# A change to a kernel

A Trainium2 kernel in Tile for eight cores. Each change is traced through the code before it is run; then its result is given, and at the end why.

## The inputs

From the reference program:

~~~python
kernel_name = 'mk_prb_d1_jaxref_r8_17d8d5'
_drawn_inputs = setup_float32
def setup_float32(seed: int=0):
    np.random.seed(seed)
    _w = jnp.asarray
    def _L0_attn_setup():
        import jax, jax.numpy as jnp
        import numpy as np
        D_MODEL = 128
        NUM_HEADS = 16
        D_HEAD = 64
        N_CTX = 256
        BATCH = 4
        NEG_INF = -10000000000.0
        key = jax.random.key(0)
        k1, k2, k3, k4, k5 = jax.random.split(key, 5)
        s = 1.0 / np.sqrt(D_MODEL).astype(np.float32)
        x = jax.random.normal(k1, (BATCH, N_CTX, D_MODEL), dtype=jnp.float32)
        W_K = jax.random.normal(k2, (NUM_HEADS, D_HEAD, D_MODEL), dtype=jnp.float32) * s
        W_Q = jax.random.normal(k3, (NUM_HEADS, D_HEAD, D_MODEL), dtype=jnp.float32) * s
        W_V = jax.random.normal(k4, (NUM_HEADS, D_HEAD, D_MODEL), dtype=jnp.float32) * s
        W_O = jax.random.normal(k5, (D_MODEL, NUM_HEADS * D_HEAD), dtype=jnp.float32) * s
        return {'x': x, 'W_K': W_K, 'W_Q': W_Q, 'W_V': W_V, 'W_O': W_O}
    _L0_attn_in = _L0_attn_setup()
    def _L0_ffn_setup():
        import jax, jax.numpy as jnp
        import numpy as np
        NUM_EXPERTS_TOTAL = 9
        TOP_K = 2
        key = jax.random.key(0)
        k0, k1, k2, k3, k4 = jax.random.split(key, 5)
        B, S, H, I = (2, 256, 128, 352)
        E = NUM_EXPERTS_TOTAL
        x = jax.random.normal(k0, (B, S, H), dtype=jnp.float32)
        Wr = jax.random.normal(k1, (H, E), dtype=jnp.float32) * 0.02
        Wg = jax.random.normal(k2, (E, H, I), dtype=jnp.float32) * 0.02
        Wu = jax.random.normal(k3, (E, H, I), dtype=jnp.float32) * 0.02
        Wd = jax.random.normal(k4, (E, I, H), dtype=jnp.float32) * 0.02
        return {'x': x, 'Wr': Wr, 'Wg': Wg, 'Wu': Wu, 'Wd': Wd}
    _L0_ffn_in = _L0_ffn_setup()
    _d = {'L0_attn_x': _L0_attn_in['x'], 'L0_attn_W_K': _L0_attn_in['W_K'], 'L0_attn_W_Q': _L0_attn_in['W_Q'], 'L0_attn_W_V': _L0_attn_in['W_V'], 'L0_attn_W_O': _L0_attn_in['W_O'], 'L0_ffn_Wr': _L0_ffn_in['Wr'], 'L0_ffn_Wg': _L0_ffn_in['Wg'], 'L0_ffn_Wu': _L0_ffn_in['Wu'], 'L0_ffn_Wd': _L0_ffn_in['Wd']}
    _x0 = _d['L0_attn_x']
    _d['L0_attn_x'] = jax.random.normal(jax.random.fold_in(jax.random.key(0), 1), (2, 1024, 128), dtype=_x0.dtype)
    del _x0
    return _d
def setup_float32(seed=0):
    import zlib
    import numpy as np
    out = dict(_drawn_inputs(seed))
    spreads = {}
    factors = {'L0_ffn_Wr': 8.0, 'L0_ffn_Wg': 8.0, 'L0_ffn_Wu': 8.0, 'L0_ffn_Wd': 8.0}
    for name, (base, spread) in spreads.items():
        noise = np.random.default_rng([zlib.crc32(name.encode()), seed]).standard_normal(out[name].shape)
        drawn = base * np.exp(spread * noise) if base else spread * noise
        out[name] = jnp.asarray(drawn.astype(out[name].dtype))
    for name, factor in factors.items():
        out[name] = (out[name] * factor).astype(out[name].dtype)
    return out
def setup_inputs():
    return {k: jnp.asarray(v).astype(jnp.bfloat16) for k, v in setup_float32(0).items()}
~~~

## The kernel

This version passes the check below.

~~~python
from contextlib import ExitStack
from concourse import bass, mybir
from concourse.libnrt import (
    PhysicalAddress,
    get_dma_mask_from_physical,
    logical_to_physical_core_id,
)
F32 = mybir.dt.float32
BF = mybir.dt.bfloat16
I32 = mybir.dt.int32
U32 = mybir.dt.uint32
AF = mybir.ActivationFunctionType
ALU = mybir.AluOpType
AX = mybir.AxisListType
ET = mybir.EngineType
CORES = 8
GROUP = 4
NE = 9
INTER = 352
N_PRE = 2
LAG = 2
DEPTH = 3
SCORE_BOUND4 = 236.0
def input_shard_spec():
    heads = ("core_b", "hbm")
    return {
        "L0_attn_x": ("core_a", None, None),
        "L0_attn_W_K": (heads, None, None),
        "L0_attn_W_Q": (heads, None, None),
        "L0_attn_W_V": (heads, None, None),
        "L0_attn_W_O": (None, heads),
    }
def _engines(src, dst, want, taken):
    free = get_dma_mask_from_physical(src, dst) & ~taken
    mine = [e for e in range(16) if free >> e & 1][:want]
    assert len(mine) == want
    return sum(1 << e for e in mine)
def _chip(arm):
    rank = arm.logical % CORES
    base = arm.logical - rank
    phys = [
        logical_to_physical_core_id((base + k) % 128, arm.node_id_4, trn_type="TRN2")
        for k in range(CORES)
    ]
    assert phys[rank] == arm.pa.phys
    return rank, phys
def kernel(tc, ins, outs):
    with tc.manual_schedule(engines={ET.PE, ET.Activation, ET.DVE, ET.Pool}):
        _body(tc, ins, outs)
def _body(tc, ins, outs):
    nc = tc.nc
    x, wk, wq, wv, wo = (ins["L0_attn_" + k] for k in ("x", "W_K", "W_Q", "W_V", "W_O"))
    wr, wg, wu, wd = (ins["L0_ffn_" + k] for k in ("Wr", "Wg", "Wu", "Wd"))
    out = outs[0]
    units = [("p", e, None) for e in range(NE)] + [
        ("q", e, e + 1 if e + 1 < NE else None) for e in range(0, NE, 2)
    ]
    cw_d = nc.dram_tensor("cw_d", [NE, 256], BF)
    with (
        tc.sbuf_pool(name="cst", bufs=1) as cst,
        tc.sbuf_pool(name="wrk", bufs=3) as wrk,
        tc.sbuf_pool(name="ptp", bufs=5) as ptp,
        tc.collective(
            replica_groups=[list(range(CORES))],
            shared_outs=[
                (recv := cst.tile([128, GROUP, 256], BF, name="recv"))[:],
                (gath := cst.tile([128, CORES, 256], BF, name="gath"))[:],
            ],
            sems=2,
        ) as cc,
        tc.psum_pool(name="ps_z", bufs=2) as ps_z,
    ):
        phase = ExitStack()
        ps_s = phase.enter_context(tc.psum_pool(name="ps_s", bufs=2))
        ps_m = phase.enter_context(tc.psum_pool(name="ps_m", bufs=2))
        xs = cst.tile([128, 8, 128], BF, name="xs")
        xflat = x[0]
        wqs = cst.tile([128, 2, 128], BF, name="wqs")
        wks = cst.tile([128, 2, 128], BF, name="wks")
        wvs = cst.tile([128, 2, 128], BF, name="wvs")
        wos = cst.tile([128, 256], BF, name="wos")
        def load_x(eng, h):
            eng.dma_start(
                out=xs[:, 4 * h : 4 * h + 4, :],
                in_=xflat[512 * h : 512 * h + 512, :].rearrange("(p t) d -> p t d", p=128),
            )
        def load_w(eng, s, w):
            eng.dma_start(out=s[:], in_=w.rearrange("(i j) h d -> (j h) i d", j=2))
        load_x(nc.sync, 0)
        load_w(nc.scalar, wqs, wq)
        load_w(nc.sync, wks, wk)
        load_x(nc.scalar, 1)
        load_w(nc.sync, wvs, wv)
        nc.sync.dma_start(out=wos[:], in_=wo[:, :])
        pid = nc.sync.partition_id()
        xm = cst.tile([128, 2, 128], BF, name="xm")
        nc.sync.dma_start(
            out=xm[:],
            in_=xflat[bass.ds((pid % GROUP) * 256, 256), :].rearrange("(p t) d -> p t d", p=128),
        )
        wrs = cst.tile([128, NE], BF, name="wrs")
        nc.sync.dma_start(out=wrs[:], in_=wr[:, :])
        wgs = cst.tile([128, NE, INTER], BF, name="wgs")
        nc.sync.dma_start(out=wgs[:], in_=wg.rearrange("e d i -> d e i"))
        wus = cst.tile([128, NE, INTER], BF, name="wus")
        nc.sync.dma_start(out=wus[:], in_=wu.rearrange("e d i -> d e i"))
        wds = cst.tile([128, NE, 3, 128], BF, name="wds")
        nc.sync.dma_start(
            out=wds[:, :, 0:2, :], in_=wd[:, 0:256, :].rearrange("e (p c) h -> p e c h", c=2)
        )
        nc.sync.dma_start(
            out=wds[0:96, :, 2, :], in_=wd[:, 256:352, :].rearrange("e p h -> p e h")
        )
        nc.scalar.preload_act_table_set("natural_log_exp_and_others")
        wtile = cst.tile([128, 512], BF, name="wtile")
        nc.vector.memset(wtile[:], 0.0)
        cwp = cst.tile([128, 2, 128], BF, name="cwp")
        nc.vector.memset(cwp[:], 0.0)
        ident = cst.tile([128, 128], BF, name="ident")
        nc.gpsimd.memset(ident[:], 1.0)
        nc.gpsimd.affine_select(
            out=ident[:], in_=ident[:], pattern=[[1, 128]], compare_op=ALU.is_equal,
            fill=0.0, base=0, channel_multiplier=-1,
        )
        eps = cst.tile([128, 1], F32, name="eps")
        nc.gpsimd.memset(eps[:], 1e-5)
        ones_b = cst.tile([128, 128], BF, name="ones_b")
        nc.gpsimd.memset(ones_b[:], 1.0 / 128.0)
        ones_f = cst.tile([128, 1], F32, name="ones_f")
        nc.gpsimd.memset(ones_f[:], 1.0)
        vaug = cst.tile([128, 8, 4, 65], BF, name="vaug")
        nc.gpsimd.memset(vaug[:, :, :, 64:65], 1.0)
        iota9 = cst.tile([128, NE], F32, name="iota9")
        nc.gpsimd.iota(iota9[:], pattern=[[1, NE]], base=0, channel_multiplier=0,
                       allow_small_or_imprecise_dtypes=True)
        def warm(n, size=512):
            wp = ps_z.tile([128, 512], F32, name="z")
            for _ in range(n):
                nc.tensor.matmul(wp[:, 0:size], lhsT=wtile[:, 0:128], rhs=wtile[:, 0:size], start=True, stop=True)
        wqkT = cst.tile([128, 2, 2, 128], BF, name="wqkT")
        wvoT = cst.tile([128, 2, 2, 128], BF, name="wvoT")
        wvT, woT = wvoT[:, 0], wvoT[:, 1]
        xnT = cst.tile([128, 1024], BF, name="xnT")
        st = cst.tile([128, 10, 6], F32, name="st")
        mv = cst.tile([128, 10, 2], F32, name="mv")
        rstd = cst.tile([128, 10], F32, name="rstd")
        xn = cst.tile([128, 8, 128], BF, name="xn")
        QT = cst.tile([128, 2, 1024], BF, name="QT")
        KT = cst.tile([128, 2, 1024], BF, name="KT")
        def stats(src, k0, k1, base):
            for t in range(k0, k1):
                nc.vector.bn_stats(st[:, t, :], src[:, t - base, :])
        def aggr(k0, k1):
            for t in range(k0, k1):
                nc.vector.bn_aggr(mv[:, t, :], st[:, t, :])
        def inv_std(k0, k1):
            nc.scalar.activation(rstd[:, k0:k1], mv[:, k0:k1, 1], AF.Ln, bias=eps[:])
            nc.scalar.activation(rstd[:, k0:k1], rstd[:, k0:k1], AF.Exp, scale=-0.5)
        def normed(eng, dst, src, k):
            eng.tensor_scalar(
                out=dst, in0=src, scalar1=mv[:, k, 0:1], scalar2=rstd[:, k : k + 1],
                op0=ALU.subtract, op1=ALU.mult,
            )
        def project(h, i, qk, eng, head=0, again=0):
            cols = slice(512 * h, 512 * h + 512)
            pp = ps_m.tile([128, 512], F32, name="m")
            for _ in range(1 + again):
                nc.tensor.matmul(pp[:], lhsT=wqkT[:, qk, i, :], rhs=xnT[:, cols], start=True, stop=True)
            dst = (QT, KT)[qk]
            if head:
                copy(eng, dst[:, i, 512 * h : 512 * h + head], pp[:, 0:head])
            copy(eng, dst[:, i, 512 * h + head : 512 * h + 512], pp[:, head:512])
        def copy(eng, dst, src):
            if eng is nc.scalar:
                eng.copy(dst, src)
            else:
                eng.tensor_copy(dst, src)
        def values(kb, eng, again=0):
            pp = ps_m.tile([128, 2, 256], F32, name="m")
            for u in [0] * again + [0, 1]:
                nc.tensor.matmul(
                    pp[:, u, :], lhsT=xnT[:, 128 * (kb + u) : 128 * (kb + u) + 128],
                    rhs=wvT.rearrange("p a b -> p (a b)"), start=True, stop=True,
                )
            copy(eng, vaug[:, kb : kb + 2, :, 0:64], pp[:].rearrange("p u (h d) -> p u h d", d=64))
        warm(4)
        pw = ps_m.tile([128, 2, 2, 128], F32, name="m")
        for k, w in enumerate((wqs, wks)):
            for i in range(2):
                nc.tensor.matmul(pw[:, k, i, :], lhsT=w[:, i, :], rhs=ident[:], start=True, stop=True)
            if k == 0:
                warm(2, 128)
        mm = ps_s.tile([128, 2, 512], F32, name="s")
        for i in range(2):
            for j in range(2):
                r = slice(64 * j, 64 * j + 64)
                nc.tensor.matmul(mm[:, j, 128 * i : 128 * i + 128], lhsT=wqs[r, i, :], rhs=wks[r, i, :],
                                 start=True, stop=True)
        stats(xs, 0, 4, 0)
        aggr(0, 4)
        inv_std(0, 4)
        nc.scalar.copy(wqkT[:], pw[:])
        mb = cst.tile([128, 2, 256], BF, name="mb")
        nc.scalar.copy(mb[:], mm[:, :, 0:256])
        stats(xs, 4, 7, 0)
        warm(2)
        warm(1, 256)
        pv = ps_m.tile([128, 2, 2, 128], F32, name="m")
        for i in range(2):
            nc.tensor.matmul(pv[:, 0, i, :], lhsT=wvs[:, i, :], rhs=ident[:], start=True, stop=True)
        for i in range(2):
            nc.tensor.matmul(pv[:, 1, i, :], lhsT=wos[:, 128 * i : 128 * i + 128], rhs=ident[:],
                             start=True, stop=True)
        normed(nc.gpsimd, xn[:, 3, :], xs[:, 3, :], 3)
        for t in range(3):
            normed(nc.vector, xn[:, t, :], xs[:, t, :], t)
        stats(xs, 7, 8, 0)
        aggr(4, 8)
        pts = [ps_z.tile([128, 256], F32, name="z") for _ in range(2)]
        for t in range(4):
            for u in range(2):
                nc.tensor.matmul(pts[u][:].rearrange("d (p t) -> d t p", t=4)[:, t, :], lhsT=xn[:, t, :],
                                 rhs=ident[:, 64 * u : 64 * u + 64], start=True, stop=True)
        nc.scalar.copy(xnT[:, 0:256], pts[0][:])
        nc.vector.tensor_copy(xnT[:, 256:512], pts[1][:])
        inv_std(4, 8)
        nc.vector.tensor_copy(wvoT[:], pv[:])
        for t in range(4, 6):
            normed(nc.gpsimd, xn[:, t, :], xs[:, t, :], t)
        project(0, 0, 0, nc.scalar)
        project(0, 0, 1, nc.vector, 128)
        for t in range(6, 8):
            normed(nc.vector, xn[:, t, :], xs[:, t, :], t)
        gg = ps_z.tile([128, 512], F32, name="z")
        for k in range(4):
            m_h = mb[:, k % 2, 128 * (k // 2) : 128 * (k // 2) + 128]
            nc.tensor.matmul(gg[:, 128 * k : 128 * k + 128], lhsT=m_h, rhs=m_h, start=True, stop=True)
        stats(xm, 8, 10, 8)
        aggr(8, 10)
        gsb = cst.tile([128, 512], BF, name="gsb")
        nc.vector.tensor_copy(gsb[:], gg[:])
        warm(1)
        zn = cst.tile([128, 8, 256], BF, name="zn")
        zT = cst.tile([128, 2, 1024], BF, name="zT")
        op = cst.tile([128, GROUP, 2, 128], BF, name="op")
        def project_a(c):
            pt = ps_m.tile([128, 2, 256], BF, name="m")
            for u in range(2):
                for i in range(2):
                    nc.tensor.transpose(pt[:, i, 128 * u : 128 * u + 128],
                                        zn[:, 2 * c + u, 128 * i : 128 * i + 128], ident[:])
            nc.vector.tensor_copy(zT[:, :, 256 * c : 256 * c + 256], pt[:])
        def project_b(c):
            po = ps_m.tile([128, 2, 128], F32, name="m")
            for t in range(2):
                for i in range(2):
                    nc.tensor.matmul(
                        po[:, t, :],
                        lhsT=zT[:, i, 256 * c : 256 * c + 256].rearrange("h (p t) -> h t p", t=2)[:, t, :],
                        rhs=woT[:, i, :], start=i == 0, stop=i == 1,
                    )
            nc.vector.tensor_copy(op[:, c, :, :], po[:])
        def scores(qg, hp, kb):
            q0 = max(512 * qg, 128 * kb)
            n = 512 * qg + 512 - q0
            sp = ps_s.tile([128, 2, 512], F32, name="s")
            for j in range(2):
                r = slice(64 * j, 64 * j + 64)
                nc.tensor.matmul(sp[:, j, 0:n], lhsT=KT[r, hp, 128 * kb : 128 * kb + 128],
                                 rhs=QT[r, hp, q0 : q0 + n], start=True, stop=True)
            pt = ptp.tile([128, 2, 512], BF, name="pt")
            nc.scalar.activation(pt[:, :, 0:n], sp[:, :, 0:n], AF.Exp, scale=0.125)
            if 128 * kb >= 512 * qg:
                nc.gpsimd.affine_select(
                    out=pt[:, :, 0:128], in_=pt[:, :, 0:128], pattern=[[0, 2], [1, 128]],
                    compare_op=ALU.is_ge, fill=0.0, base=0, channel_multiplier=-1,
                )
            return pt, q0
        zps = {}
        def weigh(qg, hp, kb, pt, q0):
            if kb == 0:
                zps[qg, hp] = [ps_z.tile([128, 2, 2, 65], F32, name="z") for _ in range(2)]
            zp = zps[qg, hp]
            for qt in range(q0 // 128, 4 * qg + 4):
                w = qt - 4 * qg
                for j in range(2):
                    nc.tensor.matmul(
                        zp[w // 2][:, w % 2, j, :],
                        lhsT=pt[:, j, 128 * qt - q0 : 128 * qt - q0 + 128],
                        rhs=vaug[:, kb, 2 * hp + j, :],
                        start=kb == 0 and w % 2 == 0 and j == 0,
                        stop=kb == qt and w % 2 == 1 and j == 1,
                        skip_group_check=True,
                    )
            if kb >= 4 * qg and kb % 2:
                v = kb % 4 // 2
                rs = wrk.tile([128, 2, 2, 1], F32, name="rs")
                nc.vector.reciprocal(rs[:], zp[v][:, :, :, 64:65])
                qt = 4 * qg + 2 * v
                nc.vector.tensor_tensor(
                    out=zn[:, qt : qt + 2, 128 * hp : 128 * hp + 128].rearrange("p a (j d) -> p a j d", d=64),
                    in0=zp[v][:, :, :, 0:64],
                    in1=rs[:].to_broadcast([128, 2, 2, 64]),
                    op=ALU.mult,
                )
        okf = cst.tile([1, 4], F32, name="okf")
        oki = cst.tile([1, 1], I32, name="oki")
        g4 = cst.tile([128, 4], F32, name="g4")
        gsq = cst.tile([128, 512], BF, name="gsq")
        def bound0():
            nc.vector.tensor_tensor(out=gsq[:], in0=gsb[:], in1=gsb[:], op=ALU.mult)
            nc.vector.tensor_reduce(out=g4[:], in_=gsq[:].rearrange("p (k c) -> p k c", k=4), axis=AX.X, op=ALU.add)
        def bound():
            g1 = ps_m.tile([128, 512], F32, name="m")
            nc.tensor.matmul(g1[0:1, 0:4], lhsT=ones_f[:], rhs=g4[:], start=True, stop=True)
            nc.vector.tensor_scalar(out=okf[:], in0=g1[0:1, 0:4], scalar1=SCORE_BOUND4, scalar2=None, op0=ALU.is_le)
            nc.vector.tensor_reduce(out=oki[:], in_=okf[:], axis=AX.X, op=ALU.min)
        def second_half():
            pt = ps_m.tile([128, 512], F32, name="m")
            for t in range(4):
                nc.tensor.matmul(pt[:].rearrange("d (p t) -> d t p", t=4)[:, t, :], lhsT=xn[:, 4 + t, :], rhs=ident[:],
                             start=True, stop=True)
            nc.vector.tensor_copy(xnT[:, 512:1024], pt[:])
        xmT = cst.tile([128, 2, 128], BF, name="xmT")
        wrh = cst.tile([128, 2, NE], BF, name="wrh")
        wrc = cst.tile([128, NE], F32, name="wrc")
        lg = cst.tile([128, 2, NE], F32, name="lg")
        mx = cst.tile([128, 2, 8], F32, name="mx")
        ix = cst.tile([128, 2, 8], U32, name="ix")
        ixf = cst.tile([128, 2, 2], F32, name="ixf")
        dl = cst.tile([128, 2, 1], F32, name="dl")
        w2 = cst.tile([128, 2, 2], F32, name="w2")
        ex = cst.tile([128, 2, 1], F32, name="ex")
        den = cst.tile([128, 2, 1], F32, name="den")
        cw = cst.tile([128, 2, NE], F32, name="cw")
        c2 = cst.tile([128, 2, NE], F32, name="c2")
        xnm = cst.tile([128, 2, 128], BF, name="xnm")
        xmn = cst.tile([128, 256], BF, name="xmn")
        cwT = cst.tile([128, 256], BF, name="cwT")
        cwb = cst.tile([128, NE, 256], BF, name="cwb")
        xe = cst.tile([128, NE, 256], BF, name="xe")
        def center():
            mu = ps_m.tile([128, NE], F32, name="m")
            nc.tensor.matmul(mu[:], lhsT=ones_b[:], rhs=wrs[:], start=True, stop=True)
            nc.vector.tensor_tensor(out=wrc[:], in0=wrs[:], in1=mu[:], op=ALU.subtract)
        def route0():
            pt = ps_m.tile([128, 2, 128], BF, name="m")
            for t in range(2):
                nc.tensor.transpose(pt[:, t, :], xm[:, t, :], ident[:])
            nc.vector.tensor_copy(wrh[:, 0, :], wrc[:])
            nc.vector.tensor_copy(xmT[:], pt[:])
            nc.vector.tensor_tensor(out=wrh[:, 1, :], in0=wrc[:], in1=wrh[:, 0, :], op=ALU.subtract)
        def route1b():
            for t in range(2):
                normed(nc.vector, xnm[:, t, :], xm[:, t, :], 8 + t)
        def route1():
            lp = ps_m.tile([128, 2, NE], F32, name="m")
            for t in range(2):
                for k in range(2):
                    nc.tensor.matmul(lp[:, t, :], lhsT=xmT[:, t, :], rhs=wrh[:, k, :], start=k == 0, stop=k == 1)
            nc.vector.tensor_copy(lg[:], lp[:])
        def route2():
            for t in range(2):
                nc.vector.max(mx[:, t, :], lg[:, t, :])
            for t in range(2):
                nc.vector.max_index(ix[:, t, :], mx[:, t, :], lg[:, t, :])
            nc.vector.tensor_sub(dl[:], mx[:, :, 1:2], mx[:, :, 0:1])
            nc.vector.tensor_copy(ixf[:], ix[:, :, 0:2])
            nc.vector.tensor_mul(dl[:], dl[:], rstd[:, 8:10].rearrange("p (t o) -> p t o", o=1))
            nc.scalar.activation(ex[:], dl[:], AF.Exp)
        def route2b():
            nc.vector.tensor_scalar(out=den[:], in0=ex[:], scalar1=1.0, scalar2=None, op0=ALU.add)
            nc.vector.reciprocal(w2[:, :, 0:1], den[:])
            nc.vector.tensor_mul(w2[:, :, 1:2], ex[:], w2[:, :, 0:1])
            for t in range(2):
                for k, dst in ((0, cw), (1, c2)):
                    nc.gpsimd.tensor_scalar(out=dst[:, t, :], in0=iota9[:], scalar1=ixf[:, t, k : k + 1],
                                            scalar2=w2[:, t, k : k + 1], op0=ALU.is_equal, op1=ALU.mult)
            nc.gpsimd.tensor_add(cwp[:, :, 0:NE], cw[:], c2[:])
        def route3():
            pt = ps_m.tile([128, 2, 128], BF, name="m")
            for t in range(2):
                nc.tensor.transpose(pt[:, t, :], xnm[:, t, :], ident[:])
            nc.vector.tensor_copy(xmn[:], pt[:].rearrange("p a b -> p (a b)"))
        def route4():
            pt = ps_m.tile([128, 2, 128], BF, name="m")
            for t in range(2):
                nc.tensor.transpose(pt[:, t, :], cwp[:, t, :], ident[:])
            nc.vector.tensor_copy(cwT[0:NE, :], pt[0:NE].rearrange("p a b -> p (a b)"))
            nc.sync.dma_start(out=cw_d[:, :], in_=cwT[0:NE, :])
            nc.sync.dma_start(
                out=cwb[:], in_=cw_d[:, :].rearrange("(o e) t -> o e t", o=1).to_broadcast([128, NE, 256])
            )
        def gated(e0, e1):
            nc.gpsimd.tensor_tensor(
                out=xe[:, e0:e1, :], in0=cwb[:, e0:e1, :],
                in1=xmn[:].rearrange("p (o t) -> p o t", o=1).to_broadcast([128, e1 - e0, 256]), op=ALU.mult,
            )
        def cols(w, e, c):
            if c == 2:
                return w[:, e, 256:352]
            return w[:, e, 0:256].rearrange("d (p c) -> d c p", c=2)[:, c, :]
        def members(unit):
            kind, a, b = unit
            if kind == "p":
                return 128, [(a, 0), (a, 1)]
            return 96, [(a, 2)] + ([(b, 2)] if b is not None else [])
        def first(dst, unit, w, rhs):
            rows, mem = members(unit)
            for k, (e, c) in enumerate(mem):
                nc.tensor.matmul(dst[0:rows, 256 * k : 256 * k + 256], lhsT=cols(w, e, c), rhs=rhs(e),
                                 start=True, stop=True)
            return rows, 256 * len(mem)
        up = {}
        def upward(n_u):
            rows, mem = members(units[n_u])
            pu = ps_m.tile([128, 512], F32, name="m")
            _, n = first(pu, units[n_u], wus, lambda e: xmn[:])
            us = cst.tile([128, 512], BF, name="us%d" % n_u)
            e0, e1 = mem[0][0], mem[-1][0]
            if e0 == e1 and len(mem) == 2:
                g = cwb[0:rows, e0 : e0 + 1, :].to_broadcast([rows, 2, 256])
            else:
                g = cwb[0:rows, e0 : e1 + 1, :]
            nc.vector.tensor_tensor(
                out=us[0:rows, 0:n].rearrange("p (k t) -> p k t", t=256),
                in0=pu[0:rows, 0:n].rearrange("p (k t) -> p k t", t=256), in1=g, op=ALU.mult,
            )
            up[n_u] = us
        S, V = nc.scalar, nc.vector
        fill = {
            0: [lambda: values(0, V, 2), second_half],
            1: [lambda: values(2, S, 1), lambda: project(1, 0, 0, V, 0, 1)],
            2: [lambda: inv_std(8, 10), center],
            3: [route0, bound0],
            4: [route1],
            5: [route2, lambda: project(1, 0, 1, V)],
            6: [route2b, lambda: values(4, V)],
            7: [lambda: values(6, V)],
            8: [route1b, route4],
            9: [lambda: project(0, 1, 0, V), bound],
            10: [lambda: project(0, 1, 1, V)],
            11: [route3],
            13: [lambda: project(1, 1, 0, V), lambda: gated(1, 2)],
            14: [lambda: upward(9)],
            16: [lambda: project(1, 1, 1, V), lambda: gated(2, 4)],
            17: [lambda: project_a(0), lambda: gated(4, 6)],
            18: [lambda: project_b(0), lambda: upward(10), lambda: gated(6, 8)],
            19: [lambda: project_a(1), lambda: upward(11), lambda: gated(8, 9)],
            20: [lambda: project_b(1), lambda: upward(12)],
            21: [lambda: upward(13)],
            22: [lambda: upward(0)],
        }
        steps = [(qg, hp, kb) for hp in range(2) for qg in range(2) for kb in range(4 * qg + 4)]
        live = []
        for k, s in enumerate(steps):
            live.append(s + scores(*s))
            late = len(live) > LAG and 0 < live[0][2] < 4 * live[0][0]
            if late:
                weigh(*live.pop(0))
            for f in fill.get(k - 1, []):
                f()
            if len(live) > LAG:
                weigh(*live.pop(0))
        hid = {}
        order = [0, 9, 1, 10, 2, 11, 3, 12, 4, 13, 5, 6, 7, 8]
        def hidden(n_u, bank):
            unit = units[n_u]
            pg = bank()
            u_ap = up[n_u] if n_u in up else bank()
            rows, n = first(pg, unit, wgs, lambda e: xmn[:])
            if n_u not in up:
                first(u_ap, unit, wus, lambda e: xe[:, e, :])
            gs = wrk.tile([128, 512], BF, name="gs")
            nc.scalar.activation(gs[0:rows, 0:n], pg[0:rows, 0:n], AF.Silu)
            hid[n_u] = rows, n, gs, u_ap
        def mult(n_u):
            rows, n, gs, u_ap = hid[n_u]
            hs = cst.tile([128, 512], BF, name="hs%d" % n_u)
            nc.vector.tensor_tensor(out=hs[0:rows, 0:n], in0=gs[0:rows, 0:n], in1=u_ap[0:rows, 0:n], op=ALU.mult)
            hid[n_u] = hs
        def s_bank():
            return ps_s.tile([128, 512], F32, name="s")
        weigh(*live.pop(0))
        hidden(order[0], s_bank)
        weigh(*live.pop(0))
        project_a(2)
        hidden(order[1], s_bank)
        project_a(3)
        project_b(2)
        mult(order[0])
        project_b(3)
        mult(order[1])
        warm(3)
        ok = nc.values_load(oki[0:1, 0:1], min_val=0, max_val=1)
        with tc.If(ok < 1):
            causal = cst.tile([128, 1920], F32, name="causal")
            nc.gpsimd.memset(causal[:], 3.0e38)
            nc.gpsimd.affine_select(
                out=causal[:], in_=causal[:], pattern=[[-1, 1920]], compare_op=ALU.is_ge,
                fill=-3.0e38, base=896, channel_multiplier=1,
            )
            with tc.For_i(0, 8, 1) as qt:
                qc = cst.tile([128, 2, 128], BF, name="qc")
                nc.vector.tensor_copy(qc[:], QT[:, :, bass.ds(qt * 128, 128)])
                for hh in range(4):
                    r = slice(64 * (hh % 2), 64 * (hh % 2) + 64)
                    sp = ps_s.tile([128, 1024], F32, name="s")
                    for k0 in range(0, 1024, 512):
                        nc.tensor.matmul(sp[:, k0 : k0 + 512], lhsT=qc[r, hh // 2, :],
                                         rhs=KT[r, hh // 2, k0 : k0 + 512], start=True, stop=True)
                    sc = cst.tile([128, 1024], F32, name="sc")
                    nc.vector.tensor_tensor(out=sc[:], in0=sp[:], in1=causal[:, bass.ds(qt * (-128) + 896, 1024)], op=ALU.min)
                    mxr = cst.tile([128, 1], F32, name="mxr")
                    nc.vector.reduce_max(mxr[:], sc[:], axis=AX.X)
                    nc.vector.tensor_scalar(out=sc[:], in0=sc[:], scalar1=mxr[:], scalar2=-3.0e38,
                                            op0=ALU.subtract, op1=ALU.max)
                    pb = cst.tile([128, 1024], BF, name="pb")
                    rsum = cst.tile([128, 1], F32, name="rsum")
                    nc.scalar.activation(pb[:], sc[:], AF.Exp, scale=0.125, accum_out=rsum[:])
                    rin = cst.tile([128, 1], F32, name="rin")
                    nc.vector.reciprocal(rin[:], rsum[:])
                    pT = cst.tile([128, 8, 128], BF, name="pT")
                    tp = ps_m.tile([128, 8, 128], BF, name="m")
                    for kb in range(8):
                        nc.tensor.transpose(tp[:, kb, :], pb[:, 128 * kb : 128 * kb + 128], ident[:])
                    nc.vector.tensor_copy(pT[:], tp[:])
                    zz = ps_z.tile([128, 64], F32, name="z")
                    for kb in range(8):
                        nc.tensor.matmul(zz[:], lhsT=pT[:, kb, :], rhs=vaug[:, kb, hh, 0:64],
                                         start=kb == 0, stop=kb == 7)
                    nc.vector.tensor_scalar(out=zn[:, bass.ds(qt, 1), 64 * hh : 64 * hh + 64],
                                            in0=zz[:].rearrange("p (o d) -> p o d", o=1), scalar1=rin[:],
                                            scalar2=None, op0=ALU.mult)
            for c in range(GROUP):
                project_a(c)
                project_b(c)
            nc.scalar.preload_act_table_set("silu_and_others")
        for arm in tc.SwitchCoreId([ET.Pool], n=512):
            rank, phys = _chip(arm)
            b = rank // GROUP
            taken, sends = 0, []
            for c in range(GROUP):
                dst = phys[GROUP * b + c]
                m = _engines(phys[rank], dst, 4, taken)
                taken |= m
                pa = PhysicalAddress.from_phys(dst)
                sends.append(bass.RemoteDMATransfer(
                    dma_engine_mask=m, srcs=[op[:, c, :, :].rearrange("p t d -> p (t d)")],
                    dsts=[bass.Dst(recv[:, rank % GROUP, :], rid=arm.pa.rid, pnc=pa.pnc, write_sem=cc.sems[0].sem)],
                ))
            cc.remote_dma_fused(sends)
        cc.wait_inc(cc.sems[0], 16, acquire=[recv[:]])
        phase.close()
        with tc.psum_pool(name="ps_g", bufs=6) as ps_g:
            acc = ps_z.tile([128, 2, 128], F32, name="z")
            racc = cst.tile([128, 2, 128], F32, name="racc")
            rows2 = racc[:].rearrange("p t d -> p (t d)")
            nc.gpsimd.tensor_add(rows2, recv[:, 0, :], recv[:, 1, :])
            nc.gpsimd.tensor_add(rows2, rows2, recv[:, 2, :])
            nc.gpsimd.tensor_add(rows2, rows2, recv[:, 3, :])
            nc.gpsimd.tensor_add(racc[:], racc[:], xm[:])
            def g_bank():
                return ps_g.tile([128, 512], F32, name="g")
            def down(idx):
                rows, mem = members(units[order[idx]])
                hs = hid[order[idx]]
                for k, (e, c) in enumerate(mem):
                    for t in range(2):
                        nc.tensor.matmul(
                            acc[:, t, :], lhsT=hs[0:rows, 256 * k + 128 * t : 256 * k + 128 * t + 128],
                            rhs=wds[0:rows, e, c, :], start=idx == 0 and k == 0 and t == 0,
                            stop=idx == len(order) - 1 and k == len(mem) - 1, skip_group_check=True,
                        )
            for k in range(N_PRE, len(order)):
                hidden(order[k], g_bank)
                if k > N_PRE:
                    mult(order[k - 1])
                if k >= DEPTH:
                    down(k - DEPTH)
            mult(order[-1])
            for k in range(len(order) - DEPTH, len(order)):
                down(k)
            res = cst.tile([128, 256], BF, name="res")
            nc.vector.tensor_tensor(out=res[:].rearrange("p (t d) -> p t d", t=2), in0=acc[:], in1=racc[:], op=ALU.add)
        for arm in tc.SwitchCoreId([ET.Pool, ET.SP], n=512):
            rank, phys = _chip(arm)
            masks = [get_dma_mask_from_physical(p, phys[0]) for p in phys]
            pa = PhysicalAddress.from_phys(phys[0])
            cc.remote_dma(gath[:, rank, :], res[:], remote_sem=cc.sems[1], pid=pa.pnc,
                          routing_id=arm.pa.rid, dma_engine_mask=masks[rank])
            if rank == 0:
                cc.wait_inc(cc.sems[1], sum(bin(m).count("1") for m in masks), acquire=[gath[:]])
                nc.sync.dma_start(
                    out=out.rearrange("b (c p t) d -> p (b c) (t d)", c=GROUP, t=2), in_=gath[:]
                )
~~~

## The check

Each version is built for the chip and then run in the instruction-level simulator with its race detector on. The run must end, and the outputs must be finite and agree with the reference within bounds. A version can fail by a data race, a semaphore race, a deadlock, NaN or inf, wrong values, a read of memory that it has not written, or a refusal by the build. The simulator fills memory that was never written with NaN and refuses most reads of bytes that still belong to an earlier tile. Tile gives a tile its slot at its first write; tiles of one tag take their slots in the order in which the code first writes them, while other ready work may be reordered; a deadlock over slots is found when the kernel is built.

## Change 1, to the kernel above

~~~diff
--- before.py
+++ after.py
@@ -17,7 +17,7 @@
 GROUP = 4
 NE = 9
 INTER = 352
-N_PRE = 2
+N_PRE = 4
 LAG = 2
 DEPTH = 3
 SCORE_BOUND4 = 236.0
@@ -235,28 +235,28 @@
         for k in range(4):
             m_h = mb[:, k % 2, 128 * (k // 2) : 128 * (k // 2) + 128]
             nc.tensor.matmul(gg[:, 128 * k : 128 * k + 128], lhsT=m_h, rhs=m_h, start=True, stop=True)
-        stats(xm, 8, 10, 8)
-        aggr(8, 10)
         gsb = cst.tile([128, 512], BF, name="gsb")
-        nc.vector.tensor_copy(gsb[:], gg[:])
+        nc.scalar.copy(gsb[:], gg[:])
         warm(1)
         zn = cst.tile([128, 8, 256], BF, name="zn")
-        zT = cst.tile([128, 2, 1024], BF, name="zT")
+        zT = cst.tile([128, GROUP, 2, 256], BF, name="zT")
         op = cst.tile([128, GROUP, 2, 128], BF, name="op")
-        def project_a(c):
-            pt = ps_m.tile([128, 2, 256], BF, name="m")
+        def m_bank(shape, dtype):
+            return ps_m.tile(shape, dtype, name="m")
+        def project_a(c, bank=m_bank):
+            pt = bank([128, 2, 256], BF)
             for u in range(2):
                 for i in range(2):
                     nc.tensor.transpose(pt[:, i, 128 * u : 128 * u + 128],
                                         zn[:, 2 * c + u, 128 * i : 128 * i + 128], ident[:])
-            nc.vector.tensor_copy(zT[:, :, 256 * c : 256 * c + 256], pt[:])
-        def project_b(c):
-            po = ps_m.tile([128, 2, 128], F32, name="m")
+            nc.vector.tensor_copy(zT[:, c, :, :], pt[:])
+        def project_b(c, bank=m_bank):
+            po = bank([128, 2, 128], F32)
             for t in range(2):
                 for i in range(2):
                     nc.tensor.matmul(
                         po[:, t, :],
-                        lhsT=zT[:, i, 256 * c : 256 * c + 256].rearrange("h (p t) -> h t p", t=2)[:, t, :],
+                        lhsT=zT[:, c, i, :].rearrange("h (p t) -> h t p", t=2)[:, t, :],
                         rhs=woT[:, i, :], start=i == 0, stop=i == 1,
                     )
             nc.vector.tensor_copy(op[:, c, :, :], po[:])
@@ -308,7 +308,8 @@
         g4 = cst.tile([128, 4], F32, name="g4")
         gsq = cst.tile([128, 512], BF, name="gsq")
         def bound0():
-            nc.vector.tensor_tensor(out=gsq[:], in0=gsb[:], in1=gsb[:], op=ALU.mult)
+            nc.gpsimd.tensor_tensor(out=gsq[:], in0=gsb[:], in1=gsb[:], op=ALU.mult)
+        def bound1():
             nc.vector.tensor_reduce(out=g4[:], in_=gsq[:].rearrange("p (k c) -> p k c", k=4), axis=AX.X, op=ALU.add)
         def bound():
             g1 = ps_m.tile([128, 512], F32, name="m")
@@ -339,6 +340,9 @@
         cwT = cst.tile([128, 256], BF, name="cwT")
         cwb = cst.tile([128, NE, 256], BF, name="cwb")
         xe = cst.tile([128, NE, 256], BF, name="xe")
+        def stats_m():
+            stats(xm, 8, 10, 8)
+            aggr(8, 10)
         def center():
             mu = ps_m.tile([128, NE], F32, name="m")
             nc.tensor.matmul(mu[:], lhsT=ones_b[:], rhs=wrs[:], start=True, stop=True)
@@ -352,7 +356,7 @@
             nc.vector.tensor_tensor(out=wrh[:, 1, :], in0=wrc[:], in1=wrh[:, 0, :], op=ALU.subtract)
         def route1b():
             for t in range(2):
-                normed(nc.vector, xnm[:, t, :], xm[:, t, :], 8 + t)
+                normed(nc.gpsimd, xnm[:, t, :], xm[:, t, :], 8 + t)
         def route1():
             lp = ps_m.tile([128, 2, NE], F32, name="m")
             for t in range(2):
@@ -431,25 +435,25 @@
         fill = {
             0: [lambda: values(0, V, 2), second_half],
             1: [lambda: values(2, S, 1), lambda: project(1, 0, 0, V, 0, 1)],
-            2: [lambda: inv_std(8, 10), center],
-            3: [route0, bound0],
-            4: [route1],
-            5: [route2, lambda: project(1, 0, 1, V)],
-            6: [route2b, lambda: values(4, V)],
-            7: [lambda: values(6, V)],
-            8: [route1b, route4],
-            9: [lambda: project(0, 1, 0, V), bound],
-            10: [lambda: project(0, 1, 1, V)],
-            11: [route3],
-            13: [lambda: project(1, 1, 0, V), lambda: gated(1, 2)],
-            14: [lambda: upward(9)],
-            16: [lambda: project(1, 1, 1, V), lambda: gated(2, 4)],
-            17: [lambda: project_a(0), lambda: gated(4, 6)],
-            18: [lambda: project_b(0), lambda: upward(10), lambda: gated(6, 8)],
-            19: [lambda: project_a(1), lambda: upward(11), lambda: gated(8, 9)],
-            20: [lambda: project_b(1), lambda: upward(12)],
-            21: [lambda: upward(13)],
-            22: [lambda: upward(0)],
+            2: [stats_m, center],
+            3: [lambda: inv_std(8, 10), route0],
+            4: [route1, bound0],
+            5: [lambda: project(1, 0, 1, V), route2],
+            6: [lambda: values(4, V), route1b],
+            7: [route2b, lambda: values(6, V)],
+            8: [lambda: project(0, 1, 0, V)],
+            9: [lambda: project(0, 1, 1, V)],
+            10: [route4, route3],
+            11: [bound1],
+            12: [lambda: project(1, 1, 0, V), bound],
+            14: [lambda: gated(2, 3)],
+            15: [lambda: project(1, 1, 1, V), lambda: gated(3, 4)],
+            16: [lambda: project_a(0), lambda: gated(4, 6)],
+            17: [lambda: project_b(0), lambda: upward(9), lambda: gated(6, 8)],
+            18: [lambda: project_a(1), lambda: upward(10), lambda: gated(8, 9)],
+            19: [lambda: project_b(1), lambda: upward(11)],
+            20: [lambda: upward(12), lambda: gated(1, 2)],
+            21: [lambda: upward(13), lambda: gated(0, 1)],
         }
         steps = [(qg, hp, kb) for hp in range(2) for qg in range(2) for kb in range(4 * qg + 4)]
         live = []
@@ -463,7 +467,7 @@
             if len(live) > LAG:
                 weigh(*live.pop(0))
         hid = {}
-        order = [0, 9, 1, 10, 2, 11, 3, 12, 4, 13, 5, 6, 7, 8]
+        order = [9, 10, 11, 12, 2, 3, 13, 4, 5, 6, 7, 8, 0, 1]
         def hidden(n_u, bank):
             unit = units[n_u]
             pg = bank()
@@ -479,19 +483,24 @@
             hs = cst.tile([128, 512], BF, name="hs%d" % n_u)
             nc.vector.tensor_tensor(out=hs[0:rows, 0:n], in0=gs[0:rows, 0:n], in1=u_ap[0:rows, 0:n], op=ALU.mult)
             hid[n_u] = hs
-        def s_bank():
-            return ps_s.tile([128, 512], F32, name="s")
+        def bank(shape=(128, 512), dtype=F32):
+            return ps_g.tile(list(shape), dtype, name="g")
         weigh(*live.pop(0))
-        hidden(order[0], s_bank)
+        phase.close()
+        phase = ExitStack()
+        ps_g = phase.enter_context(tc.psum_pool(name="ps_g", bufs=6))
+        hidden(order[0], bank)
         weigh(*live.pop(0))
-        project_a(2)
-        hidden(order[1], s_bank)
-        project_a(3)
-        project_b(2)
+        project_a(2, bank)
+        hidden(order[1], bank)
+        project_b(2, bank)
+        project_a(3, bank)
         mult(order[0])
-        project_b(3)
-        mult(order[1])
-        warm(3)
+        hidden(order[2], bank)
+        project_b(3, bank)
+        hidden(order[3], bank)
+        for k in range(1, N_PRE):
+            mult(order[k])
         ok = nc.values_load(oki[0:1, 0:1], min_val=0, max_val=1)
         with tc.If(ok < 1):
             causal = cst.tile([128, 1920], F32, name="causal")
@@ -505,12 +514,13 @@
                 nc.vector.tensor_copy(qc[:], QT[:, :, bass.ds(qt * 128, 128)])
                 for hh in range(4):
                     r = slice(64 * (hh % 2), 64 * (hh % 2) + 64)
-                    sp = ps_s.tile([128, 1024], F32, name="s")
+                    sc = cst.tile([128, 1024], F32, name="sc")
                     for k0 in range(0, 1024, 512):
-                        nc.tensor.matmul(sp[:, k0 : k0 + 512], lhsT=qc[r, hh // 2, :],
+                        sp = bank()
+                        nc.tensor.matmul(sp[:], lhsT=qc[r, hh // 2, :],
                                          rhs=KT[r, hh // 2, k0 : k0 + 512], start=True, stop=True)
-                    sc = cst.tile([128, 1024], F32, name="sc")
-                    nc.vector.tensor_tensor(out=sc[:], in0=sp[:], in1=causal[:, bass.ds(qt * (-128) + 896, 1024)], op=ALU.min)
+                        nc.vector.tensor_tensor(out=sc[:, k0 : k0 + 512], in0=sp[:],
+                                                in1=causal[:, bass.ds(qt * (-128) + (896 + k0), 512)], op=ALU.min)
                     mxr = cst.tile([128, 1], F32, name="mxr")
                     nc.vector.reduce_max(mxr[:], sc[:], axis=AX.X)
                     nc.vector.tensor_scalar(out=sc[:], in0=sc[:], scalar1=mxr[:], scalar2=-3.0e38,
@@ -521,7 +531,7 @@
                     rin = cst.tile([128, 1], F32, name="rin")
                     nc.vector.reciprocal(rin[:], rsum[:])
                     pT = cst.tile([128, 8, 128], BF, name="pT")
-                    tp = ps_m.tile([128, 8, 128], BF, name="m")
+                    tp = bank([128, 8, 128], BF)
                     for kb in range(8):
                         nc.tensor.transpose(tp[:, kb, :], pb[:, 128 * kb : 128 * kb + 128], ident[:])
                     nc.vector.tensor_copy(pT[:], tp[:])
@@ -533,8 +543,8 @@
                                             in0=zz[:].rearrange("p (o d) -> p o d", o=1), scalar1=rin[:],
                                             scalar2=None, op0=ALU.mult)
             for c in range(GROUP):
-                project_a(c)
-                project_b(c)
+                project_a(c, bank)
+                project_b(c, bank)
             nc.scalar.preload_act_table_set("silu_and_others")
         for arm in tc.SwitchCoreId([ET.Pool], n=512):
             rank, phys = _chip(arm)
@@ -551,38 +561,35 @@
                 ))
             cc.remote_dma_fused(sends)
         cc.wait_inc(cc.sems[0], 16, acquire=[recv[:]])
+        acc = ps_z.tile([128, 2, 128], F32, name="z")
+        racc = cst.tile([128, 2, 128], F32, name="racc")
+        rows2 = racc[:].rearrange("p t d -> p (t d)")
+        nc.gpsimd.tensor_add(rows2, recv[:, 0, :], recv[:, 1, :])
+        nc.gpsimd.tensor_add(rows2, rows2, recv[:, 2, :])
+        nc.gpsimd.tensor_add(rows2, rows2, recv[:, 3, :])
+        nc.gpsimd.tensor_add(racc[:], racc[:], xm[:])
+        def down(idx):
+            rows, mem = members(units[order[idx]])
+            hs = hid[order[idx]]
+            for k, (e, c) in enumerate(mem):
+                for t in range(2):
+                    nc.tensor.matmul(
+                        acc[:, t, :], lhsT=hs[0:rows, 256 * k + 128 * t : 256 * k + 128 * t + 128],
+                        rhs=wds[0:rows, e, c, :], start=idx == 0 and k == 0 and t == 0,
+                        stop=idx == len(order) - 1 and k == len(mem) - 1, skip_group_check=True,
+                    )
+        for k in range(N_PRE, len(order)):
+            hidden(order[k], bank)
+            if k > N_PRE:
+                mult(order[k - 1])
+            if k >= DEPTH:
+                down(k - DEPTH)
+        mult(order[-1])
+        for k in range(len(order) - DEPTH, len(order)):
+            down(k)
+        res = cst.tile([128, 256], BF, name="res")
+        nc.vector.tensor_tensor(out=res[:].rearrange("p (t d) -> p t d", t=2), in0=acc[:], in1=racc[:], op=ALU.add)
         phase.close()
-        with tc.psum_pool(name="ps_g", bufs=6) as ps_g:
-            acc = ps_z.tile([128, 2, 128], F32, name="z")
-            racc = cst.tile([128, 2, 128], F32, name="racc")
-            rows2 = racc[:].rearrange("p t d -> p (t d)")
-            nc.gpsimd.tensor_add(rows2, recv[:, 0, :], recv[:, 1, :])
-            nc.gpsimd.tensor_add(rows2, rows2, recv[:, 2, :])
-            nc.gpsimd.tensor_add(rows2, rows2, recv[:, 3, :])
-            nc.gpsimd.tensor_add(racc[:], racc[:], xm[:])
-            def g_bank():
-                return ps_g.tile([128, 512], F32, name="g")
-            def down(idx):
-                rows, mem = members(units[order[idx]])
-                hs = hid[order[idx]]
-                for k, (e, c) in enumerate(mem):
-                    for t in range(2):
-                        nc.tensor.matmul(
-                            acc[:, t, :], lhsT=hs[0:rows, 256 * k + 128 * t : 256 * k + 128 * t + 128],
-                            rhs=wds[0:rows, e, c, :], start=idx == 0 and k == 0 and t == 0,
-                            stop=idx == len(order) - 1 and k == len(mem) - 1, skip_group_check=True,
-                        )
-            for k in range(N_PRE, len(order)):
-                hidden(order[k], g_bank)
-                if k > N_PRE:
-                    mult(order[k - 1])
-                if k >= DEPTH:
-                    down(k - DEPTH)
-            mult(order[-1])
-            for k in range(len(order) - DEPTH, len(order)):
-                down(k)
-            res = cst.tile([128, 256], BF, name="res")
-            nc.vector.tensor_tensor(out=res[:].rearrange("p (t d) -> p t d", t=2), in0=acc[:], in1=racc[:], op=ALU.add)
         for arm in tc.SwitchCoreId([ET.Pool, ET.SP], n=512):
             rank, phys = _chip(arm)
             masks = [get_dma_mask_from_physical(p, phys[0]) for p in phys]
~~~

### Trace

1. The diff, hunk by hunk.
 - `N_PRE` goes from 2 to 4; `DEPTH` stays 3.
 - `stats(xm, 8, 10, 8)`/`aggr(8, 10)` leave the prologue. `gsb` is copied from PSUM `gg` on ScalarE.
 - `zT` becomes `[128, GROUP, 2, 256]`. `project_a`/`project_b` take a `bank` argument whose default is tag "m".
 - `bound0` moves to GpSimd, and its reduce becomes `bound1`.
 - New `stats_m`; `route1b` runs on GpSimd.
 - `fill` is rearranged and `upward(0)` is dropped.
 - `order` becomes `[9, 10, 11, 12, 2, 3, 13, 4, 5, 6, 7, 8, 0, 1]`.
 - `ps_s` and `ps_m` close after the first trailing `weigh`; `ps_g` (6 slots) opens there. `warm(3)` is removed.
 - The fallback uses `bank()` for 512-column scores. The final block loses its `with`.

2. PSUM space. Before the close: `ps_z` 2 banks, `ps_s` 2 x 4096 B = 4 banks, `ps_m` 2 banks, total 8. After it: 2 + 6 = 8. Are `ps_s` tiles still needed at the close? The two entries left in `live` hold `pt` from `ptp` in SBUF, and `weigh` reads those and `zps` in `ps_z`. Reuse of the old banks depends on recorded accesses that Tile orders. Space closes.

3. New operands. `nc.scalar.copy(gsb[:], gg[:])` reads PSUM on ScalarE, which is legal. The GpSimd `bound0` reads `gsb` and writes `gsq`, both SBUF; `route1b` reads `xm`, `mv`, `rstd` and writes `xnm`, all SBUF. No GpSimd operand is in PSUM.

4. Router chain. `fill[j]` runs at k = j+1. `stats_m` and `center` run at k=3, `inv_std(8,10)` and `route0` at 4, `route1` at 5, `route2` (reads `lg`, `rstd[:, 8:10]`) at 6, `route1b` at 7, `route2b` at 8, `route4`/`route3` at 11. Each reader follows its writer. `bound0` k=5, `bound1` 12, `bound` 13; `oki` is written before `values_load`. Closed.

5. Projections. Steps 0-3 are hp0 qg0, 4-11 hp0 qg1, 12-15 hp1 qg0, 16-23 hp1 qg1. `project(1,0,1)` runs at k=6, with KT columns 512+ first needed at step 8. `project(0,1,0)` and `(0,1,1)` run at 9 and 10, needed at 12. `project(1,1,0)` runs at 13, needed at 16. `project(1,1,1)` runs at 16, needed at 20. `values(4)` at 7 and `values(6)` at 8 precede the weighings of steps 8 and 10, done at k=10 and 12. All precede their readers.

6. `zn` readers. Step 13 is weighed at k=15, before `project_a(0)` at 17. Step 15 is weighed at 17, before `project_a(1)` at 19. Step 21 is weighed at 23, before `project_a(2)`; step 23 is weighed by the second trailing call, before `project_a(3)`. `zT[:, c, :, :]` takes `pt` `[128,2,256]`, and `zT[:, c, i, :]` is 256 columns, split (p t) as 128 x 2. Shapes agree.

7. Gated inputs. Units without `up` are 0-8. The `gated` ranges 2-3, 3-4, 4-6, 6-8, 8-9, 1-2, 0-1 cover all nine experts, after the `cwb` load issued in `route4`. `upward` covers 9-13. Nothing is missing in `xe`.

8. Slots of "g". The pre-phase first writes are: hidden 9 slot 0, project_a(2) 1, hidden 10 slot 2, project_b(2) 3, project_a(3) 4, hidden 11 slot 5, project_b(3) 0, hidden 12 slot 1. Each prior tenant has its reader already issued. In the loop `hidden` takes two banks, and a `u_ap` waits for `mult(order[k-1])`, issued after the next `hidden`: about four live, below six. No cycle appears.

9. `mult` coverage. Before the loop: 0, then 1, 2, 3. Loop k=5..13: `mult(order[4])` to `mult(order[12])`; then `mult(order[-1])`. All 14 units are multiplied once.

10. Is `down` also called for all 14? The lines are `for k in range(N_PRE, len(order))`, `if k >= DEPTH: down(k - DEPTH)`, and the tail `range(len(order) - DEPTH, len(order))`. With the old N_PRE=2: k=2 calls none, k=3 calls `down(0)`, k=13 calls `down(10)`, and the tail calls 11, 12, 13. With N_PRE=4: k=4 calls `down(1)`, k=5 `down(2)`, a middle trip k=8 `down(5)`, k=13 `down(10)`, and the tail calls 11, 12, 13. No other call exists. `down(0)` is never issued.

11. First consequence: `order[0]` is unit 9, ("q", 0, 1). Its `hs9` is computed, yet rows 256..351 of experts 0 and 1 never reach `acc`. Tokens routed to those experts lose that part of their output.

12. Second consequence: `start=idx == 0 and k == 0 and t == 0` is true only inside `down(0)`, so no matmul into `acc` starts a group. The Trainium skill's PSUM page says such a matmul adds wherever the written bit is set and overwrites where it is clear. Are the bits set in that bank? The "z" slots last held the `zps` tiles of (qg 1, hp 1), each 2*2*65 = 260 fp32 columns written by matmuls on all 128 partitions. `acc` covers columns 0..255, all within 260. ScalarE and VectorE do not clear bits, and `warm(3)`, which rewrote "z" banks, is gone. So `down(1)` adds to the old unnormalised attention sums, including row-sum columns of many exp terms. Those are finite and large beside the FFN output.

13. Could this surface as a refused read instead? `acc` takes its slot at its first write, and the final VectorE read covers bytes written under `acc`. Whether the simulator treats the accumulate itself as a read of the earlier tile is not settled by the printed lines. By written bits the stale finite numbers are added.

14. Forecast. Pool reuse, the moved router and the new `zT` layout close. The missing `down(0)` is certain on every schedule and every core: one unit is lost and stale attention sums enter `acc`, then `res` and the output. Finite wrong values are expected first; a refusal of the accumulation onto the earlier tile's bytes is the lesser possibility.

Verdict before the run: it gives wrong values (chance of passing: 2 in 100).

### Result

The version read memory that it had not written, or went out of bounds.

~~~text
concourse.bass_interp.WorkerFailure: Worker process crashed during simulation: 1 (exit code 1), 2 (exit code 1), 3 (exit code 1), 4 (exit code 1), 5 (exit code 1), 6 (exit code 1), 7 (exit code 1), 8 (exit code 1)
Worker 1 raised RuntimeError: Attempt to read data for psum tensor z_1547 (id: 104) accessed memory that's potentially conflicting with
- z_626 (line 282, id: 59)
(The other workers' errors are in this exception's `raised`, and on stderr.)
~~~

## Trying a fix

Steps 10 and 12 found it: down(0), the only group start in acc, is never issued. z_1547 is likely acc and z_626 (line 282) a zps tile in that slot; the lesser outcome of step 13 occurred. The missing downs below N_PRE - DEPTH belong before the loop.

~~~diff
--- before.py
+++ after.py
@@ -579,4 +579,6 @@
                         stop=idx == len(order) - 1 and k == len(mem) - 1, skip_group_check=True,
                     )
+        for k in range(N_PRE - DEPTH):
+            down(k)
         for k in range(N_PRE, len(order)):
             hidden(order[k], bank)
~~~

The new loop issues down(0) once; the old loop gives 1 to 10 and the tail 11 to 13, so all 14 units are summed. Its first matmul starts acc's group, and hs9 is already written by mult(order[0]). No tile is added, so PSUM stays at 2 + 6 banks. The remaining risk is an ordering fault in the moved router or pool reuse that the crash hid, which looks small. Chance of passing: 90 in 100.

The patched version passed the check.

The pass confirms that one `down(0)` before the loop restores the missing start and unit 9's term, in the simulator only, since the patched version was not run on a chip. The patch cures the fault and gives up none of the change. The call could also go inside the loop at k=4. The change's other hunks ran only together, so none is proven alone.

## Why change 1 failed

The rule is the PSUM page's: a matmul without a start flag adds where the written bit is set, so it needs the old value. Together with the check's refusal of bytes that still belong to an earlier tile, that stops the run at such a matmul. Before the change `N_PRE` was below `DEPTH`, so the loop's k=3 issued `down(0)`. By that page a chip would add onto stale sums where bits are set, and lose unit 9's term regardless.

The trace in hindsight. Steps 10 to 12 found the cause; the class was wrong. Step 13 asked the deciding question, then closed it with "By written bits the stale finite numbers are added", and step 14 ranked the refusal as "the lesser possibility". The check states that the simulator refuses most reads of bytes that still belong to an earlier tile, and step 12 had itself placed `acc` columns 0..255 inside a 260-column `zps` tile whose bits were set. The refusal comes before any output can be compared.

Step 2 counts "two entries left in `live`" at the close, but the first trailing `weigh` has popped one of the two, so one is left; its operands are in the places the step names, so its conclusion stands. Step 8 is loose: it says "about four live" without a count per trip, and its "In the loop `hidden` takes two banks" is false for unit 13, which has an `up` entry and takes one; the patched version's pass shows no deadlock there. Step 12's "`warm(3)`, which rewrote "z" banks, is gone" is inexact, since one `warm` call takes one tile and so one bank. It does not matter: those writes would leave bits set, in another tile's bytes. The lost term of step 11 is a second effect of the same missing call, and the patched version has the term again.

To carry over. When a prologue constant such as `N_PRE` changes, list every index that `down` receives, from the lagged call `down(k - DEPTH)` and from every other call, and confirm that every unit's index occurs exactly once, with the one carrying `start=` first. Any missing index loses its term. If the start is missing in a reused PSUM bank whose written bits are set and whose bytes still belong to an earlier tile, forecast the simulator's refusal of the earlier tile's bytes before wrong values.
